# A change to a kernel

A Trainium2 kernel in raw Bass. Each change is traced through the code before it is run; then its result is given, and at the end why.

## The kernel

This version passes the check below. Parts that the changes do not touch are left out, as marked.

~~~python
# ... lines 1 to 4 stand in the diff
from concourse import mybir
def build_program(nc, t, out):
    f32, i32 = mybir.dt.float32, mybir.dt.int32
    ALU, ACT, AX = mybir.AluOpType, mybir.ActivationFunctionType, mybir.AxisListType
    ds = bass.ds
    P = 128
    N, D = t["x"].shape
    E, ED = t["edge_attr_16"].shape
    LAYERS = t["L1_gnn_W1"].shape[0]
    HEADS, DK = t["L0_gnn_rel_att"].shape[:2]
    J = 4
    CHUNK = J * P
    CHUNKS = -(-E // CHUNK)
    EP = CHUNKS * CHUNK
    WINDOWS = -(-N // P)
# ... lines 20 to 22 left out
    STEPS = CHUNKS + WINDOWS - 1
    LAST = STEPS
    assert STEPS % 2 == 0 and CHUNKS % 4 == 0 and WINDOWS % 2 == 1
    RING = 7
    GROUP = 7
# ... lines 28 to 30 left out
    AGGW = D + HEADS + 1
# ... lines 32 to 34 left out
    CHUNK_, SLOT_, WIN_, GROUP_, END_ = (0, 255), (8, 7), (11, 63), (17, 7), (20, 1)
    UNROLL = 4
    BEFORE = 1
    ROWS = 2 * UNROLL
    assert LAST % UNROLL == 0 and GROUP >= UNROLL
    assert CHUNKS <= 255 and RING <= 7 and WINDOWS < 63 and WINDOWS // GROUP < 8
    assert LAST + ROWS <= 2 * P
    HALVES = ((0, 4), (4, 7))
# ... lines 43 to 49 stand in the diff
            return ctx.enter_context(nc.sbuf_tensor(name, shape, dt))
        def pb(name, shape, dt=f32):
            return ctx.enter_context(nc.psum_tensor(name, shape, dt))
        def sem(name):
            return ctx.enter_context(nc.semaphore(name))
        def dram(name, shape, dt=f32):
            return nc.dram_tensor(name, shape, dt).ap()
        src_d = dram("src_padded", (2, EP), i32)
        attr_d = dram("edge_attr_padded", (EP, ED))
        dst_d = dram("dst_padded", (EP,))
        steps_d = dram("step_table_rows", (2 * P,), i32)
        kv_d = dram("kv_rows", (NP, 2 * D))
        tab_d = dram("node_rows", (2, NP, D))
        v_d = dram("value_rows_by_edge", (CHUNKS, P, J * D))
        score_d = dram("scores_by_edge", (EP * HEADS,))
# ... lines 65 to 70 stand in the diff
        sums = sb("sums", [P, max(WINDOWS * AGGW, kv_words)])
        agg = sums[:, 0:WINDOWS * AGGW].rearrange("p (w k) -> p w k", k=AGGW)
        kv_rows = sums[:, 0:kv_words].rearrange("p (s j d) -> p s j d", s=RING, j=J)
        score = sb("score", [P, CHUNKS, FH])
        q_res = sb("q_res", [P, WINDOWS + 1, D])
# ... lines 76 to 78 left out
        ring = rows[:, 0:RING * CHUNK].rearrange("p (s j d) -> p s j d", s=RING, j=J)
        dst_rows = rows[:, 0:RING * CHUNK].rearrange("p (s e) -> p s e", s=RING)
        vals = rows[:, :].rearrange("p (s j k) -> p s j k", s=RING, j=J)
# ... lines 82 to 87 stand in the diff
        gate = sb("gate", [P, 2, J, D])
        group_y = gate[:, :, :, :].rearrange("p u j d -> p (u j) d")[:, 0:GROUP]
        GROUP_WORDS = GROUP * D
        nodes = sb("nodes", [P, 3 * GROUP_WORDS])
# ... lines 92 to 96 left out
        self_t = score_words[:, GROUP_WORDS:2 * GROUP_WORDS]
        node_u = nodes[:, 0:2 * D].rearrange("p (u d) -> p u d", d=D)
        node_t = nodes[:, GROUP_WORDS:GROUP_WORDS + 2 * D].rearrange("p (u d) -> p u d", d=D)
# ... lines 100 to 105 stand in the diff
        group_nmr = sb("group_nmr", [P, GROUP])
# ... lines 107 to 130 left out
        ident = sb("ident", [P, P])
# ... lines 132 to 141 left out
        cf = sb("cf", [P, 3, 2])
        wf = sb("wf", [P, 3, 2])
        div = sb("div", [P, WINDOWS])
        div_i = sb("div_i", [P, WINDOWS], i32)
# ... lines 146 to 151 stand in the diff
        mv = sb("mv", [P, WINDOWS, 2])
# ... lines 153 to 180 left out
        ends = sb("ends", [P, 4, HEADS])
# ... lines 182 to 185 left out
        ps_seg = [pb("ps_seg0", [P, 512]), pb("ps_seg1", [P, 512])]
        ps_big = [pb("ps_big0", [P, 512]), pb("ps_big1", [P, 512])]
        seg_banks = lambda k: ps_seg + ps_big if isinstance(k, int) and k == 1 else ps_seg
        ps_t = [pb("ps_t0", [P, 512]), pb("ps_t1", [P, 512])]
        ps_mm = [pb("ps_mm0", [P, 512]), pb("ps_mm1", [P, 512])]
        numbers = ps_mm[0][:, 0:P]
# ... lines 192 to 199 left out
        lasts_spread = sem("lasts_spread")
# ... lines 201 to 206 stand in the diff
        w_turned = sem("w_turned")
# ... lines 208 to 217 left out
        h0_ready = sem("h0_ready")
# ... lines 219 to 221 left out
        qkv_kept = sem("qkv_kept")
        h0_kept = sem("h0_kept")
# ... lines 224 to 247 left out
        rows_ready = sem("rows_ready")
        onehot_ready = sem("onehot_ready")
# ... lines 250 to 255 left out
        segsum_ready = sem("segsum_ready")
        agg_added = sem("agg_added")
# ... lines 258 to 260 left out
        agg_cleared = sem("agg_cleared")
        agg_zeroed = sem("agg_zeroed")
        gates_added = sem("gates_added")
        msg_ready = sem("msg_ready")
# ... lines 265 to 270 left out
        node_turned = sem("node_turned")
# ... lines 272 to 274 left out
        node_mm2_ready = sem("node_mm2_ready")
# ... lines 276 to 297 left out
        LIN_PASS = CONV_PASS + 2
# ... lines 299 to 304 stand in the diff
        def wait_alone(eng, name, semaphore, value):
            eng.wait_ge(semaphore, value).then_inc(waits_alone[name], 1)
        def one_before(value, count):
            return nc.s_assert_within(value - 1, 0, count - 2, skip_runtime_bounds_check_because="it is inside an If of value != 0")
        class Chain:
            def __init__(self, eng, semaphore, base=0):
                self.eng, self.sem, self.base, self.n = eng, semaphore, base, 0
            def __call__(self, ins, alone=False):
                ins.then_inc(self.sem, 1)
                self.n += 1
                if alone:
                    wait_alone(self.eng, "dve", self.sem, self.base + self.n)
                else:
                    self.eng.wait_ge(self.sem, self.base + self.n)
        load_no = itertools.count()
        class StepRow:
            def __init__(self, rows, at):
                self.rows, self.at = rows, at
            def get(self, field, most, step=0):
                shift, mask = field
                value = (self.rows[self.at + step] >> shift) & mask
                return nc.s_assert_within(value, 0, most, skip_runtime_bounds_check_because="the table holds no more")
            def ends(self, step):
                return (self.rows[self.at + step] >> END_[0]) != 0
        def each_step(eng, name, body, after=None, buffers=2, behind=None, turns=(0, LAST // UNROLL)):
            def load_rows(first):
                regs = [eng.alloc_register(f"{name}_row{i}_{next(load_no)}") for i in range(ROWS)]
                eng.load(regs, steps[0:1, ds(first, ROWS)])
                return [eng.snap(r, donate=True) for r in regs], regs
            def make_turn(i):
                rows_, regs = load_rows(i * UNROLL)
                for n in range(UNROLL):
                    body(i * UNROLL + (n + 1), (n + 1) % buffers, i * (UNROLL // 2) + (n + 1) // 2, StepRow(rows_, n + 1 + BEFORE))
                    if behind is not None and n + 1 in behind:
                        turn_ = StepRow(rows_, UNROLL + BEFORE)
                        with eng.If(turn_.ends(-1 - UNROLL)):
                            behind[n + 1](turn_.get(GROUP_, GROUPS - 1, -1 - UNROLL))
                if after is not None:
                    after(i * UNROLL + UNROLL, StepRow(rows_, UNROLL + BEFORE))
                for r in regs:
                    eng.free_register(r)
            begin, end = turns
            if begin == 0:
                rows_, regs = load_rows(0)
                body(0, 0, 0, StepRow(rows_, BEFORE))
                for r in regs:
                    eng.free_register(r)
            if end - begin == 1:
                make_turn(begin)
            else:
                with engine_loop(eng, begin, end) as i:
# ... lines 356 to 361 stand in the diff
            with engine_loop(eng, 1, WINDOWS // 2) as i:
                body(i * 2, 0, i)
                body(i * 2 + 1, 1, i)
# ... lines 365 to 381 left out
        def is_first(s):
            return isinstance(s, int) and s == 0
# ... lines 384 to 418 left out
        def _(sp):
# ... lines 420 to 460 left out
            sp.dma_start(dst_ch[:, :].rearrange("p (c j) -> p c j", j=J),
                         dst_d.rearrange("(c p j) -> p c j", p=P, j=J)).then_inc(dst_ch_loaded, 16)
            sp.wait_ge(table_made, 1)
# ... lines 464 to 469 stand in the diff
                wait_alone(sp, "sp", qkv_kept, w + 1)
# ... lines 471 to 485 left out
            def load_free(first, count):
                regs = [sp.alloc_register(f"free_at{i}_{next(load_no)}") for i in range(count)]
                sp.load(regs, free_at[0:1, ds(first, count)])
                return [sp.snap(r, donate=True) & 255 for r in regs], regs
            def chunk_pass(k, kind, read_sem, read_base, table=0, also=None):
# ... lines 491 to 522 left out
                wait_alone(sp, "sp", read_sem, read_base)
# ... lines 524 to 535 left out
                def make_turn(turn, half, more=True):
                    early = 0 if isinstance(turn, int) and turn == 1 else 1
                    freed, regs = load_free(turn * RING - (RING + early), RING + early)
                    for r in range(RING):
                        if kind == "scores":
                            wait_alone(sp, "sp", read_sem, freed[early + r])
                            sp.wait_ge(spilled[r], turn * 16).then_inc(slot_free, 1)
                        elif gathers:
                            sp.wait_ge(read_sem, freed[early + r] + read_base).then_inc(slot_free, 1)
                        else:
                            wait_alone(sp, "sp", read_sem, freed[early + r] + read_base)
                        fill(turn * RING + r, r)
                        if kind == "scores":
                            follow(turn, r)
                            if r == 1 and early:
                                wait_alone(sp, "sp", score_added, freed[0])
                                store_scores(turn - 2)
                    if gathers and more:
                        load_idx(turn + 1, 1 - half)
                    for reg in regs:
                        sp.free_register(reg)
# ... lines 557 to 570 left out
            sp.wait_ge(score_added, N_STEP)
# ... lines 572 to 576 left out
            sp.wait_ge(exp_ready, HEADS)
# ... lines 578 to 584 stand in the diff
                one = lambda a: a[ds(l, 1)]
# ... lines 586 to 593 left out
            sp.wait_ge(gates_added, LAYERS * N_STEP)
# ... lines 595 to 599 left out
        def _(pool):
# ... lines 601 to 641 left out
            def gather_pass(k, table, gated=False):
                first = isinstance(k, int) and k == 0
# ... lines 644 to 651 left out
                def body(c, n, pair):
                    half, r = divmod(n, RING)
                    turn = pair * 2 + half
                    if r == 0:
                        pool.wait_ge(idx_loaded[half], (pairs_before + pair + 1) * 16)
                    wait_alone(pool, "pool", slot_free, before * RING + c + 1)
                    for j in range(J):
                        pool.indirect_dma_start(
                            target[:, r, j, :], None, table,
                            bass.IndirectOffsetOnAxis(ap=idx[:, half, r, j:j + 1], axis=0)).then_inc(rows_landed[r], 16)
                        if first:
                            if j == 0 and not (isinstance(c, int) and c < 2):
                                tell_rows((r - 2) % RING, turn if r >= 2 else turn - 1)
                        elif j == J - 2 and not is_first(c):
                            tell_rows((r - 1) % RING, turn if r >= 1 else turn - 1)
# ... lines 667 to 669 left out
            def keep_h(w, u, turn):
                pool.wait_ge(h0_ready, w + 1)
# ... lines 672 to 677 stand in the diff
                wait_alone(pool, "pool", values_landed[r], (turn + 1) * 16)
                nc.gpsimd.tensor_copy(vals[:, r, :, D:D + HEADS],
                                      score[:, ds(c, 1), :].rearrange("p c (j h) -> p (c j) h", h=HEADS))
                nc.gpsimd.tensor_tensor(
# ... lines 682 to 685 left out
                    op=ALU.mult).then_inc(weighted, 1)
# ... lines 687 to 696 left out
        def _(pe):
# ... lines 698 to 772 left out
            def sum_segments(k, s, u, row, width, rhs, ready, ready_at):
                if not (isinstance(k, int) and k == 1):
                    pe.wait_ge(onehot_ready, onehot_no(k, s))
                for sem_, at in zip(ready, ready_at):
                    pe.wait_ge(sem_, at)
                banks = seg_banks(k)
                if len(banks) > 2 and not (isinstance(s, int) and s < len(banks)):
                    pe.wait_ge(agg_added, s - 3)
                for j in range(J):
                    last = nc.tensor.matmul(banks[u % len(banks)][:, 0:width], onehots[:, u, j, :], rhs(j), start=j == 0, stop=j == J - 1)
                last.then_inc(segsum_ready, 1)
# ... lines 784 to 808 left out
            def attend(s, u, turn, row):
                slot = row.get(SLOT_, RING - 1)
                if u % 2 == 0:
                    pe.wait_ge(even_ready, turn + 1)
                else:
                    pe.wait_ge(onehot_ready, N_ONEHOT + turn + 1)
                sum_segments(1, s, u, row, COLS, lambda j: vals[:, ds(slot, 1), j, :].rearrange("p s k -> p (s k)"),
                             (weighted,), (row.get(CHUNK_, CHUNKS - 1) + 1,))
            pe.wait_ge(ones_set, 1)
            for turns in ((0, 1), (1, LAST // UNROLL)):
# ... lines 819 to 824 stand in the diff
                def layer_turn(g):
                    turn_group(n, g, halves_u)
                def layer_hidden(g):
# ... lines 828 to 831 left out
                                         start=True, stop=True).then_inc(node_mm1_ready, 1)
# ... lines 833 to 854 stand in the diff
                k = CONV_PASS + i_conv
                n_conv = sum_no(k)
                def conv_turn(g):
                    turn_group(n_conv, g, halves_u if i_conv < 2 else halves_u + halves_self)
                def conv_sum(g):
                    if i_conv < 2:
                        sum_products(n_conv, g, halves_u, lambda i: [(of_window(group_t, i), w_conv[:, i_conv, :])],
                                     lambda h: wait_alone(pe, "pe", node_t_ready, g * 2 + (n_conv * GROUPS * 2 + h + 2)))
                    else:
# ... lines 864 to 874 stand in the diff
        def _(act):
            act.sem_inc(node_t_ready, 1)
# ... lines 877 to 963 left out
            def copy_group(n, g, copies):
                for m, (to, bank, (a, b)) in enumerate(copies):
                    act.wait_ge(node_turned, (n * GROUPS + g) * 2 + (g * (len(copies) - 2) + (m + 2)))
                    nc.scalar.copy(to[:, a * P:b * P], bank[:, 0:(b - a) * P]).then_inc(node_t_ready, 1)
# ... lines 968 to 983 left out
            def finish_and_store(g):
# ... lines 985 to 991 left out
                act.sem_inc(deviation_used, 1)
# ... lines 993 to 996 left out
            act.sem_inc(deviation_used, 1)
            mark_even(1, 0, 0, 0)
            nc.scalar.copy(agg[:, :, :], zero_col[:, :].rearrange("p (a b) -> p a b", a=1)
                           .to_broadcast([P, WINDOWS, AGGW])).then_inc(agg_zeroed, 1)
            each_step(act, "act", mark, buffers=4, behind={2: lambda g: copy_group(0, g, copies_u), 3: attend_group})
            finish_and_store(GROUPS - 2)
# ... lines 1003 to 1008 stand in the diff
                        act.wait_ge(node_mm1_ready, (l * GROUPS + g) * 2 + (h + 1))
                        nc.scalar.activation(group_h[:, a * P:b * P], ps_t[h][:, 0:(b - a) * P], ACT.Silu,
                                             bias=b1_col[:, 0:1]).then_inc(node_h_ready, 1)
                def layer_store(g):
# ... lines 1013 to 1024 stand in the diff
# ... lines 1025 to 1038 left out
        def _(dve):
# ... lines 1040 to 1130 left out
            slot_f, group_f, end_f = (table_f[:, n, :] for n in range(3))
            divide(cf[:, 0, :], RING, None, slot_f)
# ... lines 1133 to 1138 stand in the diff
            chain(V.scalar_tensor_tensor(tabi[:, :], end_f, float(1 << SLOT_[0]), cf[:, 0, :], ALU.mult, ALU.add))
            dve.sem_inc(table_made, 1)
# ... lines 1141 to 1152 left out
            V.tensor_copy(b_qkv[:, 1:3, :].rearrange("p a d -> p (a d)"), ps_big[1][:, 0:2 * D]).then_inc(w_ready, 1)
# ... lines 1154 to 1240 left out
            V.tensor_copy(ends[:, 2, :], b_e[:, 0, :]).then_inc(ends_ready, 1)
# ... lines 1242 to 1252 left out
            for h in range(HEADS):
                chain(V.scalar_tensor_tensor(b_e[:, :, h], from_left, carry[:, 0, h:h + 1], b_e[:, :, h], ALU.add, ALU.max))
                chain(V.scalar_tensor_tensor(b_e[:, :, h], from_right, carry[:, 1, h:h + 1], b_e[:, :, h], ALU.add, ALU.max))
# ... lines 1256 to 1261 stand in the diff
                                       numbers.rearrange("p (a n) -> p a n", a=1).to_broadcast([P, J, P]),
# ... lines 1263 to 1296 stand in the diff
            def summed(h, banks=ps_t):
                first, end = HALVES[h]
                return banks[h][:, 0:(end - first) * D].rearrange("p (w d) -> p w d", d=D)
            def win(a, w, width=D):
                return a[:, ds(w, 1), 0:width].rearrange("p w d -> p (w d)")
# ... lines 1302 to 1322 left out
            OPS_NORM = OPS_STATISTICS + 1
# ... lines 1324 to 1329 stand in the diff
                                grp(agg, g).rearrange("p w (h d) -> p w h d", d=DK),
                                rden[:, :, :].rearrange("p w (h a) -> p w h a", a=1).to_broadcast([P, GROUP, HEADS, DK]),
                                ALU.mult).then_inc(node_in_ready, 1)
            def add_attention(g):
                wait_alone(dve, "dve", node_mm2_ready, g * 2 + 2)
# ... lines 1335 to 1339 left out
                dve.sem_inc(node_finished, 1)
# ... lines 1341 to 1354 left out
            dve.wait_ge(segsum_ready, sum_no(1) * N_STEP)
            def mark_ahead(s, u, row, n):
                mark_edges(1, s + n, (u + n) % 4, row.get(CHUNK_, CHUNKS - 1, n), row.get(WIN_, WINDOWS, n))
            def attend(s, u, turn, row):
                if is_first(s):
                    mark_ahead(s, u, row, 1)
                if u % 2 == 1:
# ... lines 1362 to 1368 stand in the diff
                with dve.If(row.ends(-1)):
                    g = row.get(GROUP_, GROUPS - 1, -1)
                    wait_alone(dve, "dve", node_turned, g * 2 + 1)
                    wait_alone(dve, "dve", agg_added, s)
                    start_attention(g)
            wait_alone(dve, "dve", agg_zeroed, 1)
# ... lines 1375 to 1380 stand in the diff
                k = l + L1_PASS
                def start_layer(g):
                    do = Chain(dve, group_chain[1], (l * GROUPS + g) * OPS_LAYER)
                    V.tensor_tensor(group_u, grp(h_res, g), grp(agg, g), ALU.add).then_inc(node_in_ready, 1)
# ... lines 1385 to 1387 left out
                def finish_layer(g):
# ... lines 1389 to 1392 left out
                    dve.sem_inc(node_finished, 1)
# ... lines 1394 to 1403 left out
                    with dve.If(l == LAYERS - 1):
# ... lines 1405 to 1407 left out
                        own(V.scalar_tensor_tensor(grp(h_res, g), group_y[:, :, :], 0.0, across(dinv[:, ds(g * GROUP, GROUP)]),
# ... lines 1409 to 1423 stand in the diff
                def start_conv(g):
                    if i < 2:
                        V.tensor_tensor(group_u, grp(h_res, g), grp(agg, g), ALU.add).then_inc(node_in_ready, 1)
# ... lines 1427 to 1429 left out
                def finish_conv(g):
                    do = Chain(dve, group_chain[2 + i], g * OPS_CONV[i])
                    if i == 2:
                        V.tensor_tensor(of_half(x_res, g, 0), of_half(x_res, g, 0), summed(0), ALU.add)
                        V.tensor_tensor(of_half(x_res, g, 1), of_half(x_res, g, 1), summed(1), ALU.add).then_inc(node_finished, 1)
                        wait_alone(dve, "dve", node_finished, sum_no(k) * GROUPS + g + 2)
                        dve.sem_inc(group_done, 1)
                    else:
# ... lines 1438 to 1442 left out
                        dve.sem_inc(node_finished, 1)
                        do(V.tensor_tensor(grp(h_res, g), grp(h_res, g), down(b_conv[:, i, :]), ALU.add), alone=True)
                        if i == 0:
                            V.scalar_tensor_tensor(grp(h_res, g), grp(h_res, g), 0.0, across(dinv[:, ds(g * GROUP, GROUP)]),
                                                   ALU.max, ALU.mult).then_inc(group_done, 1)
                        else:
                            do(V.scalar_tensor_tensor(grp(x_res, g), grp(h_res, g), 0.0, grp(x_res, g), ALU.max, ALU.add),
                               alone=True)
# ... lines 1451 to 1465 stand in the diff
        'L2_gnn_b1', 'L2_gnn_W2', 'L2_gnn_b2', 'L3_gnn_W', 'L3_gnn_W_self']
# ... lines 1467 to 1480 left out
~~~

## The check

Each version is built for the chip and then run in the instruction-level simulator with its race detector on. The run must end, and the outputs must be finite and agree with the reference within bounds. A version can fail by a data race, a semaphore race, a deadlock, NaN or inf, wrong values, a read of memory that it has not written, or a refusal by the build. The simulator fills memory that was never written with NaN and refuses most reads of bytes that still belong to an earlier tile. The race detector takes semaphore waits and drains, with what follows from them, as order. Queue order serves between TensorE's matmuls and transposes, except in the row-tile case below; on another engine it does not order a compute instruction's write after an earlier compute instruction's read, whatever the distance. It also counts as data races, when nothing orders them, two engines on one PSUM bank and 32-partition quadrant, reads included; two matmuls from different row tiles of one tiling mode into one bank and quadrant; and two Pool instructions in which different Q7 cores both read or both write the same 16 partitions, the cores being counted from each operand's start partition. A wait on an engine's compute instruction covers its earlier compute instructions. Most reads of SBUF or PSUM bytes last written under another tensor's name are refused, padding included.

## Change 1, to the kernel above

~~~diff
--- before.py
+++ after.py
@@ -1,4 +1,4 @@
-from contextlib import ExitStack
+from contextlib import ExitStack, contextmanager
 import itertools
 import numpy as np
 import concourse.bass as bass
@@ -43,7 +43,7 @@
     assert HALVES[-1][1] == GROUP
     N_ONEHOT = LAST + 2
     N_STEP = LAST + 1
-    N_AGG = LAST
+    N_AGG = LAST + 1
     ctx = ExitStack()
     with ctx:
         def sb(name, shape, dt=f32):
@@ -65,6 +65,8 @@
         weight_d = dram("weights_by_edge", (EP * HEADS,))
         attr_sorted_d = dram("edge_attr_sorted", (EP, ED))
         gate_d = dram("gates_by_edge", (CHUNKS, P, J * D))
+        words_d = dram("step_words_by_field", (5, 2 * P), i32)
+        away_d = dram("distances_by_step", (2 * P, CHUNK))
         x_res = sb("x_res", [P, WINDOWS, D])
         h_res = sb("h_res", [P, WINDOWS, D])
         kv_words = RING * J * 2 * D
@@ -82,6 +84,18 @@
         gates = q_res[:, :, :].rearrange("p w d -> p (w d)")[:, 0:RING * J * D]\
             .rearrange("p (s j d) -> p s j d", s=RING, j=J)
         assert D == P
+        SUM_, SLOTS_, COUNT_, ENDS_, ENDED_ = range(5)
+        TURNS_ = LAST // UNROLL
+        SUM_WORDS, ROW_WORDS = 8, 12
+        q_flat = q_res[:, :, :].rearrange("p w d -> p (w d)")
+        away_at = RING * J * D
+        sum_words_at = away_at + (LAST + 2) * J
+        row_words_at = sum_words_at + TURNS_ * SUM_WORDS
+        assert row_words_at + TURNS_ * ROW_WORDS <= (WINDOWS + 1) * D
+        away = q_flat[:, away_at:sum_words_at]
+        sum_words = q_flat[0:1, sum_words_at:row_words_at].bitcast(i32).rearrange("a (i n) -> a i n", n=SUM_WORDS)
+        row_words = q_flat[0:1, row_words_at:row_words_at + TURNS_ * ROW_WORDS].bitcast(i32)\
+            .rearrange("a (i n) -> a i n", n=ROW_WORDS)
         onehots = sb("onehots", [P, 4, J, P])
         onehot, msg = onehots[:, 0:2], onehots[:, 2:4]
         onehot_t = onehot
@@ -100,6 +114,8 @@
         w_qkv = nodes[:, 2 * D:5 * D].rearrange("p (a d) -> p a d", d=D)
         b_qkv = nodes[:, GROUP_WORDS + 2 * D:GROUP_WORDS + 5 * D].rearrange("p (a d) -> p a d", d=D)
         dst_flat = nodes[:, 2 * GROUP_WORDS:2 * GROUP_WORDS + FLAT]
+        away_rows = nodes[:, 0:2 * CHUNK].rearrange("p (g e) -> p g e", g=2)
+        assert 2 * CHUNK <= 2 * GROUP_WORDS
         prod = msg[:, 0, :, 0:D]
         part = sb("part", [P, 2, FH])
         apart = sb("apart", [P, 2, J])
@@ -146,6 +162,9 @@
         table_f = sb("table_f", [P, 3, 2])
         pos_f = sb("pos_f", [P, 3, 2])
         tabi = sb("tabi", [P, 2], i32)
+        word = sb("word", [P, 5, 2], i32)
+        chunk_of = sb("chunk_of", [P, 2], i32)
+        base_of = sb("base_of", [P, 2])
         steps = sb("steps", [1, 2 * P], i32)
         ones_row = sb("ones_row", [P, P])
         stats = sb("stats", [P, WINDOWS, 6])
@@ -201,6 +220,13 @@
         table_made = sem("table_made")
         table_stored = sem("table_stored")
         steps_loaded = sem("steps_loaded")
+        words_made = sem("words_made")
+        words_stored = sem("words_stored")
+        words_loaded = sem("words_loaded")
+        away_fetched = sem("away_fetched")
+        away_made = sem("away_made")
+        away_stored = sem("away_stored")
+        away_loaded = sem("away_loaded")
         cleared = sem("cleared")
         params_loaded = sem("params_loaded")
         x_loaded = sem("x_loaded")
@@ -299,6 +325,7 @@
         GATE_TURNS = CHUNKS // UNROLL
         assert CHUNKS % UNROLL == 0 and UNROLL % 2 == 0 and GATE_TURNS < LAST // UNROLL
         sum_no = lambda k: k - 1
+        WORD_LOADS = 11
         N_ODD = LAST // 2 + 1
         onehot_no = lambda k, s: k * N_ONEHOT + s + (1 if isinstance(k, int) and k == 0 else N_ODD - N_ONEHOT + 1)
         GROUPS = WINDOWS // GROUP
@@ -356,6 +383,29 @@
                     make_turn(i)
         def engine_loop(eng, first, end):
             return eng.Fori(first, end)
+        def each_turn(eng, name, table, columns, body, turns=(0, LAST // UNROLL)):
+            def make_turn(i):
+                regs = [eng.alloc_register(f"{name}_word{n}_{next(load_no)}") for n in range(columns.stop - columns.start)]
+                eng.load(regs, table[0:1, ds(i, 1), columns].rearrange("a i n -> a (i n)"))
+                body(i, [eng.snap(r, donate=True) for r in regs])
+                for r in regs:
+                    eng.free_register(r)
+            begin, end = turns
+            if end - begin == 1:
+                make_turn(begin)
+            else:
+                with engine_loop(eng, begin, end) as i:
+                    make_turn(i)
+        @contextmanager
+        def clamped(eng, words, least, most):
+            regs = [eng.alloc_register(f"clamped{n}_{next(load_no)}") for n in range(len(words))]
+            for r, value in zip(regs, words):
+                eng.reg_alu(r, value, least, ALU.max)
+            yield [up_to(eng.snap(r, donate=True), most) for r in regs]
+            for r in regs:
+                eng.free_register(r)
+        def up_to(value, most):
+            return nc.s_assert_within(value, 0, most, skip_runtime_bounds_check_because="the table holds no more")
         def each_window(eng, body):
             body(0, 0, 0)
             body(1, 1, 0)
@@ -464,6 +514,8 @@
             sp.dma_start(steps_d.rearrange("(g p) -> p g", p=P), tabi[:, :]).then_inc(table_stored, 16)
             sp.wait_ge(table_stored, 16)
             sp.dma_start(steps[0:1, :], steps_d.rearrange("(a s) -> a s", a=1)).then_inc(steps_loaded, 16)
+            sp.wait_ge(words_made, 1)
+            sp.dma_start(words_d.rearrange("f (g p) -> p f g", p=P), word[:, :, :]).then_inc(words_stored, 16)
             sp.dma_start(tab_d[1].rearrange("(p w) d -> p (w d)", p=P),
                          score[:, :, :].rearrange("p c k -> p (c k)")[:, 0:WINDOWS * D]).then_inc(table_cleared, 16)
             def store_kv(w, u, turn):
@@ -578,7 +630,31 @@
             sp.dma_start(flat(weight_d), scan_a).then_inc(weights_stored, 16)
             sp.wait_ge(weights_stored, 16)
             sp.dma_start(score[:, 0:RING, :], by_chunk(weight_d)[:, 0:RING, :]).then_inc(first_weights_loaded, 16)
+            def load_words():
+                sp.wait_ge(away_made, 2)
+                sp.dma_start(away_d.rearrange("(g p) e -> p g e", p=P), away_rows[:, :, :]).then_inc(away_stored, 16)
+                sp.wait_ge(words_stored, 16)
+                by_turn = lambda field, first, count: words_d[field:field + 1, first:first + LAST]\
+                    .rearrange("a (i n) -> a i n", n=UNROLL)[:, :, 0:count]
+                for to, source in (
+                    (sum_words[0:1, :, 0:4], by_turn(SUM_, BEFORE, 4)),
+                    (sum_words[0:1, :, 4:5], by_turn(ENDS_, 0, 1)),
+                    (sum_words[0:1, :, 5:6], by_turn(ENDED_, 0, 1)),
+                    (sum_words[0:1, :, 6:7], by_turn(ENDS_, UNROLL, 1)),
+                    (sum_words[0:1, :, 7:8], by_turn(ENDED_, UNROLL, 1)),
+                    (row_words[0:1, :, 0:4], by_turn(SLOTS_, BEFORE + 1, 4)),
+                    (row_words[0:1, :, 4:5], by_turn(SLOTS_, BEFORE + 1 + UNROLL, 1)),
+                    (row_words[0:1, :, 5:9], by_turn(COUNT_, BEFORE + 1, 4)),
+                    (row_words[0:1, :, 9:10], by_turn(COUNT_, BEFORE + 1 + UNROLL, 1)),
+                    (row_words[0:1, :, 10:11], by_turn(ENDS_, 0, 1)),
+                    (row_words[0:1, :, 11:12], by_turn(ENDED_, 0, 1)),
+                ):
+                    sp.dma_start(to, source).then_inc(words_loaded, 16)
+                sp.wait_ge(away_stored, 16)
+                sp.dma_start(away.rearrange("p (s j) -> p s j", j=J),
+                             away_d[BEFORE:BEFORE + LAST + 2, :].rearrange("s (p j) -> p s j", j=J)).then_inc(away_loaded, 16)
             def load_weights():
+                load_words()
                 sp.dma_start(score[:, RING:CHUNKS, :], by_chunk(weight_d)[:, RING:CHUNKS, :]).then_inc(weights_loaded, 16)
             chunk_pass(1, "values", segsum_ready, 0, also=load_weights)
             def layer_loads(l):
@@ -672,6 +748,12 @@
                 nc.gpsimd.tensor_copy(h_res[:, ds(w, 1), :], node_u[:, u:u + 1, :]).then_inc(h0_kept, 1)
             each_window(pool, keep_h)
             gather_pass(0, kv_d)
+            wait_alone(pool, "pool", words_made, 1)
+            wait_alone(pool, "pool", h0_kept, WINDOWS)
+            wait_alone(pool, "pool", qkv_kept, WINDOWS)
+            for g in range(2):
+                pool.indirect_dma_start(away_rows[:, g, :], None, dst_d.rearrange("(c e) -> c e", e=CHUNK),
+                                        bass.IndirectOffsetOnAxis(ap=chunk_of[:, g:g + 1], axis=0)).then_inc(away_fetched, 16)
             pool.wait_ge(first_weights_loaded, 16)
             nc.gpsimd.memset(vals[:, :, :, D + HEADS:COLS], 1.0).then_inc(ones_set, 1)
             def weigh(c, r, turn):
@@ -819,6 +901,9 @@
                 each_step(pe, "pe", attend, buffers=4, behind={1: attend_turn, 2: attend_sum}, turns=turns)
             attend_turn(GROUPS - 1)
             attend_sum(GROUPS - 1)
+            pe.wait_ge(words_loaded, 16 * WORD_LOADS)
+            def chunk_words(tile_, slot, first, count):
+                return tile_.rearrange("p s j d -> p (s j d)")[:, ds(slot + first, count)]
             with pe.Fori(0, LAYERS) as l:
                 k = l + L1_PASS
                 n = l + 1
@@ -833,22 +918,53 @@
                 def layer_sum(g):
                     sum_products(n, g, halves_u, lambda i: [(of_window(group_h, i), w2[:, :])],
                                  lambda h: wait_alone(pe, "pe", node_h_ready, (l * GROUPS + g) * 2 + (h + 1)))
-                def add_gates(s, c, slot, u):
-                    pe.wait_ge(rows_ready, c + sum_no(k) * CHUNKS + 1)
-                    if is_first(s):
-                        wait_alone(pe, "pe", msg_ready, l * N_STEP)
+                add_base = pe.snap(l * N_STEP)
+                def add_gates(slot, u, marked):
+                    for source in (gates, ring):
+                        pe.lower_ap(chunk_words(source, slot, 0, CHUNK))
                     for n, source in enumerate((gates, ring)):
-                        last = nc.tensor.matmul(ps_big[u][:, :], ident[:, :],
-                                                source[:, ds(slot, 1), :, :].rearrange("p s j d -> p (s j d)"),
+                        if n == 1:
+                            pe.wait_ge(onehot_ready, marked)
+                        last = nc.tensor.matmul(ps_big[u][:, :], ident[:, :], chunk_words(source, slot, 0, CHUNK),
                                                 start=n == 0, stop=n == 1)
                     last.then_inc(gates_added, 1)
-                add_gates(0, 0, 0, 0)
-                def edge_layer(s, u, turn, row):
-                    if not (isinstance(s, int) and s == LAST):
-                        add_gates(s + 1, row.get(CHUNK_, CHUNKS - 1, 1), row.get(SLOT_, RING - 1, 1), 1 - u)
-                    sum_segments(k, s, u, row, D, lambda j: msg[:, u, j, 0:D], (msg_ready,), (l * N_STEP + s + 1,))
-                for turns in ((0, LAST // UNROLL - 1), (LAST // UNROLL - 1, LAST // UNROLL)):
-                    each_step(pe, "pe", edge_layer, behind={1: layer_turn, 2: layer_hidden, 3: layer_sum}, turns=turns)
+                def sum_messages(u, told):
+                    pe.wait_ge(msg_ready, told)
+                    for j in range(J):
+                        last = nc.tensor.matmul(ps_seg[u][:, 0:D], onehots[:, u, j, :], msg[:, u, j, 0:D],
+                                                start=j == 0, stop=j == J - 1)
+                    last.then_inc(segsum_ready, 1)
+                row_base = pe.snap(sum_no(k) * CHUNKS)
+                mark_base = pe.snap(onehot_no(k, 0))
+                pe.wait_ge(rows_ready, row_base + 1)
+                wait_alone(pe, "pe", msg_ready, add_base)
+                add_gates(0, 0, mark_base)
+                def first_step(i, words):
+                    with clamped(pe, words[5:6], 1, CHUNKS) as counts:
+                        pe.wait_ge(rows_ready, row_base + counts[0])
+                        add_gates(up_to(words[0], (RING - 1) * CHUNK), 1, mark_base)
+                    sum_messages(0, add_base + 1)
+                each_turn(pe, "pe", row_words, slice(0, 8), first_step, (0, 1))
+                def layer_steps(i, words, more):
+                    told = [pe.compute_val(i * UNROLL + add_base + (n + 1)) for n in range(1, UNROLL + 1)]
+                    marked = [pe.compute_val(i * UNROLL + mark_base + n) for n in range(1, UNROLL + 1)]
+                    steps_to = UNROLL if more else UNROLL - 1
+                    with clamped(pe, words[6:6 + steps_to], 1, CHUNKS) as counts:
+                        landed = [pe.compute_val(row_base + c) for c in counts]
+                    for n in range(1, UNROLL + 1):
+                        u = n % 2
+                        if more or n < UNROLL:
+                            pe.wait_ge(rows_ready, landed[n - 1])
+                            add_gates(up_to(words[n], (RING - 1) * CHUNK), 1 - u, marked[n - 1])
+                        else:
+                            wait_alone(pe, "pe", onehot_ready, marked[n - 1])
+                        sum_messages(u, told[n - 1])
+                        part = {1: layer_turn, 2: layer_hidden, 3: layer_sum}.get(n)
+                        if part is not None:
+                            with pe.If(words[10] != 0), clamped(pe, words[11:12], 0, GROUPS - 1) as group:
+                                part(group[0])
+                for begin, end, more in ((0, TURNS_ - 1, True), (TURNS_ - 1, TURNS_, False)):
+                    each_turn(pe, "pe", row_words, slice(0, 12), lambda i, words: layer_steps(i, words, more), (begin, end))
                 for part in (layer_turn, layer_hidden, layer_sum):
                     part(GROUPS - 1)
             for i_conv in range(3):
@@ -864,11 +980,29 @@
                         sum_products(n_conv, g, halves_u, lambda i: [(of_window(group_t, i), w_conv[:, 2, :]),
                                                                     (of_window(self_t, i), w_conv[:, 3, :])],
                                      lambda h: wait_alone(pe, "pe", node_t_ready, g * 4 + (n_conv * GROUPS * 2 + h + 4)))
-                def convolve(s, u, turn, row):
-                    slot = row.get(SLOT_, RING - 1)
-                    sum_segments(k, s, u, row, D, lambda j: ring[:, ds(slot, 1), j, :].rearrange("p s d -> p (s d)"),
-                                 (), ())
-                each_step(pe, "pe", convolve, behind={1: conv_turn, 2: conv_sum})
+                def sum_rows(slot, u, marked):
+                    pe.wait_ge(onehot_ready, marked)
+                    for j in range(J):
+                        last = nc.tensor.matmul(ps_seg[u][:, 0:D], onehots[:, u, j, :], chunk_words(ring, slot, j * D, D),
+                                                start=j == 0, stop=j == J - 1)
+                    last.then_inc(segsum_ready, 1)
+                pe.wait_ge(rows_ready, n_conv * CHUNKS + 1)
+                sum_rows(0, 0, onehot_no(k, 0))
+                def conv_steps(i, words):
+                    marked = [pe.compute_val(i * UNROLL + onehot_no(k, n)) for n in range(1, UNROLL + 1)]
+                    with clamped(pe, words[5:5 + UNROLL], 1, CHUNKS) as counts:
+                        landed = [pe.compute_val(c + n_conv * CHUNKS) for c in counts]
+                    for n in range(1, UNROLL + 1):
+                        slot = up_to(words[n - 1], (RING - 1) * CHUNK)
+                        pe.wait_ge(rows_ready, landed[n - 1])
+                        for j in range(J):
+                            pe.lower_ap(chunk_words(ring, slot, j * D, D))
+                        sum_rows(slot, n % 2, marked[n - 1])
+                        part = {1: conv_turn, 2: conv_sum}.get(n)
+                        if part is not None:
+                            with pe.If(words[10] != 0), clamped(pe, words[11:12], 0, GROUPS - 1) as group:
+                                part(group[0])
+                each_turn(pe, "pe", row_words, slice(0, 12), conv_steps)
                 conv_turn(GROUPS - 1)
                 conv_sum(GROUPS - 1)
         @block.scalar
@@ -1003,6 +1137,7 @@
             copy_group(0, GROUPS - 1, copies_u)
             finish_and_store(GROUPS - 1)
             nc.scalar.activation(silu_of_zero[:, 1:2], zero_col[:, :], ACT.Silu)
+            act.wait_ge(words_loaded, 16 * WORD_LOADS)
             with act.Fori(0, LAYERS) as l:
                 def hidden(g):
                     for h, (a, b) in enumerate(HALVES):
@@ -1013,12 +1148,23 @@
                     hidden(g)
                     with act.If(g != 0):
                         store_group(l + 1, one_before(g, GROUPS), (l + 1) & 1)
-                def relu(s, u, turn, row):
-                    wait_alone(act, "act", segsum_ready, s + (l + 1) * N_STEP - (0 if is_first(s) else 1))
-                    act.wait_ge(gates_added, l * N_STEP + s + 1)
+                add_base = act.snap(l * N_STEP)
+                def relu(u, added):
+                    act.wait_ge(gates_added, added)
                     nc.scalar.activation(msg[:, u, :, 0:D], ps_big[u][:, :].rearrange("p (j d) -> p j d", d=D), ACT.Relu)\
                         .then_inc(msg_ready, 1)
-                each_step(act, "act", relu, behind={2: lambda g: copy_group(l + 1, g, copies_u), 3: layer_store})
+                def relu_steps(i, words):
+                    added = [act.compute_val(i * UNROLL + add_base + (n + 1)) for n in range(1, UNROLL + 1)]
+                    for n in range(1, UNROLL + 1):
+                        relu(n % 2, added[n - 1])
+                        if n == 2:
+                            with act.If(words[0] != 0), clamped(act, words[1:2], 0, GROUPS - 1) as group:
+                                copy_group(l + 1, group[0], copies_u)
+                        if n == 3:
+                            with act.If(words[0] != 0), clamped(act, words[1:2], 0, GROUPS - 1) as group:
+                                layer_store(group[0])
+                relu(0, add_base + 1)
+                each_turn(act, "act", row_words, slice(10, 12), relu_steps)
                 copy_group(l + 1, GROUPS - 1, copies_u)
                 hidden(GROUPS - 1)
                 store_group(l + 1, GROUPS - 2, (l + 1) & 1)
@@ -1133,6 +1279,14 @@
             for v, group in ((1, end_f), (2, group_f)):
                 divide(wf[:, v, :], GROUP, group, pos_f[:, v, :])
             chain(V.tensor_tensor(end_f, end_f, group_f, ALU.subtract))
+            V.tensor_scalar(word[:, SUM_, :], wf[:, 0, :], float(AGGW), None, ALU.mult)
+            V.tensor_scalar(word[:, SLOTS_, :], slot_f, float(CHUNK), None, ALU.mult)
+            V.tensor_scalar(word[:, COUNT_, :], cf[:, 0, :], 1.0, None, ALU.add)
+            V.tensor_copy(word[:, ENDS_, :], end_f)
+            V.tensor_copy(chunk_of[:, :], cf[:, 0, :])
+            V.tensor_scalar(base_of[:, :], wf[:, 0, :], float(P), None, ALU.mult)
+            V.tensor_copy(word[:, ENDED_, :], group_f).then_inc(words_made, 1)
+            dve.wait_ge(words_made, 1)
             chain(V.scalar_tensor_tensor(end_f, end_f, float(1 << END_[0] - GROUP_[0]), group_f, ALU.mult, ALU.add))
             chain(V.scalar_tensor_tensor(end_f, end_f, float(1 << GROUP_[0] - WIN_[0]), wf[:, 0, :], ALU.mult, ALU.add))
             chain(V.scalar_tensor_tensor(end_f, end_f, float(1 << WIN_[0] - SLOT_[0]), slot_f, ALU.mult, ALU.add))
@@ -1256,6 +1410,10 @@
                 V.tensor_tensor(a_e[:, :, h], score_e[:, :, h], b_e[:, :, h], ALU.subtract).then_inc(shifted, 1)
             dve.wait_ge(shifted, HEADS)
             add_skip(EARLY, GROUPS)
+            dve.wait_ge(away_fetched, 32)
+            for g in range(2):
+                V.tensor_scalar(away_rows[:, g, :], away_rows[:, g, :], base_of[:, g:g + 1], None, ALU.subtract)\
+                    .then_inc(away_made, 1)
             chain(V.tensor_copy(numbers, iota_f[:, :]))
             def mark_edges(k, s, u, c, w):
                 V.scalar_tensor_tensor(onehots[:, u, :, :],
@@ -1263,34 +1421,42 @@
                                        win_base[:, ds(w, 1)],
                                        dst_of(c).rearrange("p (j a) -> p j a", a=1).to_broadcast([P, J, P]),
                                        ALU.add, ALU.is_equal).then_inc(onehot_ready, 1)
-            def begin_pass(k):
-                dve.wait_ge(segsum_ready, sum_no(k) * N_STEP)
-                wait_alone(dve, "dve", agg_cleared, sum_no(k) * GROUPS)
-                if isinstance(k, int):
-                    dve.wait_ge(rows_ready, sum_no(k) * CHUNKS + 1)
-                mark_edges(k, 0, 0, 0, 0)
-            def mark_next(k, s, u, row):
-                if isinstance(k, int):
-                    dve.wait_ge(rows_ready, row.get(CHUNK_, CHUNKS - 1, 1) + (sum_no(k) * CHUNKS + 1))
-                mark_edges(k, s + 1, 1 - u, row.get(CHUNK_, CHUNKS - 1, 1), row.get(WIN_, WINDOWS, 1))
-            def add_previous(k, s, u, row, width):
-                dve.wait_ge(agg_added, s - 1 + sum_no(k) * N_AGG)
-                mine = win(agg, row.get(WIN_, WINDOWS - 1, -1), width)
-                V.tensor_tensor(mine, mine, seg_banks(k)[(u - 1) % len(seg_banks(k))][:, 0:width], ALU.add).then_inc(agg_added, 1)
-            def update_groups(k, start, finish, halves=2):
-                n = sum_no(k)
+            def mark_step(at, u):
+                V.scalar_tensor_tensor(onehots[:, u, :, :],
+                                       numbers.rearrange("p (a n) -> p a n", a=1).to_broadcast([P, J, P]), 0.0,
+                                       away[:, ds(at, J)].rearrange("p (j a) -> p j a", a=1).to_broadcast([P, J, P]),
+                                       ALU.add, ALU.is_equal).then_inc(onehot_ready, 1)
+            def sum_pass(k, start, finish, halves=2):
+                n_ = sum_no(k)
+                base = dve.snap(n_ * N_STEP)
+                wait_alone(dve, "dve", agg_cleared, n_ * GROUPS)
+                dve.wait_ge(segsum_ready, base)
+                mark_step(0, 0)
+                mark_step(J, 1)
                 def end_group(g):
-                    wait_alone(dve, "dve", node_mm2_ready, (n * GROUPS + g) * 2 + 2)
+                    wait_alone(dve, "dve", node_mm2_ready, (n_ * GROUPS + g) * 2 + 2)
                     finish(g)
-                def after(s, row):
-                    with dve.If(row.ends(-1 - UNROLL)):
-                        end_group(row.get(GROUP_, GROUPS - 1, -1 - UNROLL))
-                    with dve.If(row.ends(-1)):
-                        g = row.get(GROUP_, GROUPS - 1, -1)
-                        wait_alone(dve, "dve", node_turned, (n * GROUPS + g) * 2 + (g * (halves - 2) + 1))
-                        wait_alone(dve, "dve", agg_added, s + n * N_AGG)
+                def steps_of(i, words):
+                    upto = [dve.compute_val(i * UNROLL + base + n) for n in range(UNROLL + 1)]
+                    for n in range(1, UNROLL + 1):
+                        mine = sums[:, ds(up_to(words[n - 1], (WINDOWS - 1) * AGGW), D)]
+                        at = i * (UNROLL * J) + (n + 1) * J
+                        dve.wait_ge(agg_added, upto[n - 1])
+                        dve.lower_ap(mine)
+                        dve.lower_ap(away[:, ds(at, J)])
+                        dve.wait_ge(segsum_ready, upto[n])
+                        V.tensor_tensor(mine, mine, ps_seg[(n - 1) % 2][:, 0:D], ALU.add).then_inc(agg_added, 1)
+                        mark_step(at, (n + 1) % 2)
+                    with dve.If(words[4] != 0), clamped(dve, words[5:6], 0, GROUPS - 1) as group:
+                        end_group(group[0])
+                    with dve.If(words[6] != 0), clamped(dve, words[7:8], 0, GROUPS - 1) as group:
+                        g = group[0]
+                        wait_alone(dve, "dve", node_turned, (n_ * GROUPS + g) * 2 + (g * (halves - 2) + 1))
+                        wait_alone(dve, "dve", agg_added, upto[UNROLL])
                         start(g)
-                return after, lambda: end_group(GROUPS - 1)
+                each_turn(dve, "dve", sum_words, slice(0, 8), steps_of)
+                end_group(GROUPS - 1)
+                dve.sem_inc(agg_added, 1)
             def of_half(a, g, h):
                 first, end = HALVES[h]
                 return a[:, ds(g * GROUP + first, end - first), :]
@@ -1324,6 +1490,7 @@
             OPS_ATT = 1 + OPS_STATISTICS
             def start_attention(g):
                 do = Chain(dve, att_chain, g * 2)
+                wait_alone(dve, "dve", away_stored, 16)
                 do(V.tensor_scalar(rden[:, :, :], agg[:, ds(g * GROUP, GROUP), D:D + HEADS], 1e-30, None, ALU.max), alone=True)
                 do(V.reciprocal(rden[:, :, :], rden[:, :, :]), alone=True)
                 V.tensor_tensor(group_u.rearrange("p w (h d) -> p w h d", d=DK),
@@ -1362,7 +1529,9 @@
                     mark_ahead(s, u, row, 2)
                 if not is_first(s):
                     dve.wait_ge(segsum_ready, s)
-                    add_previous(1, s, u, row, AGGW)
+                    dve.wait_ge(agg_added, s - 1)
+                    mine = win(agg, row.get(WIN_, WINDOWS - 1, -1), AGGW)
+                    V.tensor_tensor(mine, mine, seg_banks(1)[(u - 1) % len(seg_banks(1))][:, 0:AGGW], ALU.add).then_inc(agg_added, 1)
             def after_attend(s, row):
                 with dve.If(row.ends(-1 - UNROLL)):
                     finish_attention(row.get(GROUP_, GROUPS - 1, -1 - UNROLL))
@@ -1375,6 +1544,9 @@
             each_step(dve, "dve", attend, after_attend, buffers=4, behind={3: add_attention})
             add_attention(GROUPS - 1)
             finish_attention(GROUPS - 1)
+            dve.sem_inc(agg_added, 1)
+            dve.wait_ge(words_loaded, 16 * WORD_LOADS)
+            dve.wait_ge(away_loaded, 16)
             inverse_root(chain, dinv[:, :], agg[:, :, D + HEADS], 1.0, root_all[:, 0, :], root_all[:, 1, :])
             OPS_LAYER, OPS_RESIDUAL = OPS_STATISTICS + 4, 1 + OPS_NORM + 1
             with dve.Fori(0, LAYERS) as l:
@@ -1409,15 +1581,7 @@
                                                    ALU.max, ALU.mult), alone=True)
                         assert own.n == OPS_RESIDUAL
                     dve.sem_inc(group_done, 1)
-                begin_pass(k)
-                def edge_layer(s, u, turn, row):
-                    dve.wait_ge(segsum_ready, sum_no(k) * N_STEP + s)
-                    if not is_first(s):
-                        add_previous(k, s, u, row, D)
-                    mark_next(k, s, u, row)
-                after, end_last = update_groups(k, start_layer, finish_layer)
-                each_step(dve, "dve", edge_layer, after)
-                end_last()
+                sum_pass(k, start_layer, finish_layer)
             OPS_CONV = (2, 3 + OPS_NORM, 0)
             for i in range(3):
                 k = CONV_PASS + i
@@ -1451,15 +1615,7 @@
                             normalise(do, x_res, g)
                             V.tensor_scalar(grp(h_res, g), group_y[:, :, :], 0.0, None, ALU.max).then_inc(group_done, 1)
                     assert do.n == OPS_CONV[i]
-                begin_pass(k)
-                def convolve(s, u, turn, row):
-                    dve.wait_ge(segsum_ready, sum_no(k) * N_STEP + s)
-                    if not is_first(s):
-                        add_previous(k, s, u, row, D)
-                    mark_next(k, s, u, row)
-                after, end_last = update_groups(k, start_conv, finish_conv, 2 if i < 2 else 4)
-                each_step(dve, "dve", convolve, after)
-                end_last()
+                sum_pass(k, start_conv, finish_conv, 2 if i < 2 else 4)
 _INS = ['x', 'src', 'dst', 'edge_attr_16', 'L0_gnn_Wk', 'L0_gnn_bk', 'L0_gnn_Wq', 'L0_gnn_bq', 'L0_gnn_Wv', 'L0_gnn_bv',
         'L0_gnn_Wa', 'L0_gnn_ba', 'L0_gnn_rel_att', 'L0_gnn_rel_msg', 'L0_gnn_rel_pri', 'L0_gnn_skip', 'L1_gnn_We',
         'L1_gnn_be', 'L1_gnn_W1', 'L1_gnn_b1', 'L1_gnn_W2', 'L1_gnn_b2', 'L1_gnn_gamma', 'L1_gnn_beta', 'L2_gnn_W1',
~~~

### Trace

1. The diff, hunk by hunk.
- `N_AGG` becomes `LAST + 1`.
- New DRAM `words_d`, `away_d`.
- Views `away`, `sum_words`, `row_words` inside `q_res`, behind `gates`.
- View `away_rows` on `nodes[:, 0:2*CHUNK]`.
- Tiles `word`, `chunk_of`, `base_of`; seven semaphores; `WORD_LOADS = 11`.
- Helpers `each_turn`, `clamped`, `up_to`.
- SP stores `word`; `load_words` stores `away_rows` and loads 11 word slices and `away`.
- Pool gathers `dst_d` rows into `away_rows`.
- PE layer and conv passes rewritten over `row_words`.
- ACT `relu` loses its `segsum_ready` wait.
- DVE makes the words, subtracts `base_of`; `sum_pass` replaces `begin_pass`, `mark_next`, `add_previous`, `update_groups`; `agg_added` gains one increment per pass.

2. Sizes. `WINDOWS*AGGW` tables, `WINDOWS < 63`, odd, and groups of 7 suggest WINDOWS = 49; the input shapes are not printed. With 49, `q_res` has 6400 words, `away_at` = 3584, and (LAST+2)*4 + 20*LAST/4 = 9*LAST + 8 <= 2816 holds for any LAST <= 248. `2*CHUNK` = 1024 <= 1792. New tiles add under 100 bytes per partition. Both asserts close.

3. The `word` chain on DVE. `end_f` is read by the `ENDS_` copy and rewritten by the next `chain`. The last copy carries `.then_inc(words_made, 1)` and `dve.wait_ge(words_made, 1)` follows, which covers the earlier reads. SP and Pool both wait `words_made` before reading `word` and `chunk_of`.

4. Gather into `away_rows`. Its bytes are `node_u` and most of `w_qkv` (columns 256 to 640). Pool waits `h0_kept` and `qkv_kept` at WINDOWS, so the node-phase users are finished. The index `chunk_of` is `cf[:, 0, :]` for all 256 table rows, and `dst_d` viewed as `(c e)` has only CHUNKS rows. Can padding rows hold -1 or CHUNKS? `clamped(..., 1, CHUNKS)` on COUNT = c+1 clamps from below only, which hints at low raw values, yet `cf[:, 0, :]` is packed unshifted under mask 255 in `tabi`. The lines making `cf` are left out; this stays open.

5. Later users of `nodes`. DVE waits `away_fetched` at 32 (two DMAs), subtracts, increments `away_made` to 2. SP waits 2 and stores. `start_attention` writes `group_u` only after `wait_alone(dve, "dve", away_stored, 16)`. `group_t` is written by ACT after `node_turned`, which follows `node_in_ready` and so that wait. Does `away_made` come early enough? It precedes the attention pass, and `load_words` runs as `also` inside pass 1; no cycle shows in the printed lines.

6. Writes into `q_res`. `load_words` comes after `exp_ready` and `score_added` at N_STEP on SP, so q reads are over. All reads use views of `q_res`, one name. Words loaded: `sum_words` 0 to 7; `row_words` 0 to 11; PE reads `slice(0, 12)`, all written. `words_loaded` has 11 DMAs and is waited only at 176. The widest source slice ends at 6 + LAST <= 256, since LAST <= 248.

7. The shape of those DMAs. `by_turn(ENDS_, 0, 1)` is `[1, TURNS_, 4][:, :, 0:1]`: one 4-byte element per turn, stride 4. The Trainium skill, page "DMA: Bandwidth & Descriptors", says such a pattern lowers to one descriptor per element; at most 62 descriptors, legal on the chip. The `word` store `f (g p) -> p f g` has last stride 128, ten elements per partition, and the same lowering applies. Whether the builder refuses is not shown.

8. Word indexing. Table row = step + 1. SUM turn i, word n-1 is row 1+4i+n-1, step 4i+n-1: the step added at s = 4i+n. Correct. `words[4]` is row 4i, old `ends(-1-UNROLL)` = 5-5 = 0; `words[6]` is row 4i+4, old index 4. SLOTS word m is step 4i+m+1: conv uses `words[n-1]` = step s, layer uses `words[n]` = step s+1, with counts `words[5+..]` and `words[6+..]` matching. `away` entry s is row s+1, read at `(s+1)*J` up to s+1 = LAST+1; LAST+2 entries exist.

9. Counts of `onehot_ready`. `sum_pass` marks 2 + LAST = N_ONEHOT per pass, as before. Mark s raises it to `onehot_no(k, s)`. `agg_added`: attention LAST + 1, each pass LAST + 1, so pass n_ starts at `base`; add at s waits base+s-1: s=1 waits base, s=LAST waits base+LAST-1. Consistent. The bare `dve.sem_inc(agg_added, 1)` follows `end_group`; the last group's `wait_alone(agg_added, upto[UNROLL])` has seen the final add, so values cannot be met by the wrong increment, provided the last group ends at row LAST, as the passing structure needs.

10. Onehot and PSUM order, conv. DVE at s waits segsum base+s (sum s-1 done), adds from `ps_seg[(s-1)%2]`, marks s+1 into buffer (s-1)%2: safe. PE sum s+1 waits mark s+1, which covers the add before it, so the bank is free. At pass start `segsum_ready >= base` frees both buffers. But buffer 1: the previous pass's last mark (LAST+1, odd) wrote buffer 1 and the new `mark_step(J, 1)` writes it again; buffer 0 was written by mark LAST. Are these writes ordered? `end_group` waits `node_mm2_ready` and `finish` chains with waits on later DVE instructions, which cover earlier ones; for conv i=2 nothing follows.

11. Layer pass, `msg` and `relu`. ACT relu s writes `msg[u]`, read by sum s-2, and now waits only `gates_added` base+s+1. PE issues add_gates(s) after sum(s-2) in step s-1, and matmuls complete in order, so that increment covers the read. For s=0 and 1 the previous layer's sums precede likewise. `ps_big[u]` rewrite: add_gates(s+1) overwrites the bank relu(s-1) read; PE waited `msg_ready` for s-1 in sum(s-1), earlier. For s=0, `wait_alone(msg_ready, add_base)`; this covers step 1 too.

12. Layer pass, onehot waits. Step s waits `marked` = mark_base+s inside add_gates(s+1), before sum s; the last step uses `wait_alone`. `first_step` waits mark_base for sum 0. Deadlock check: of the sums, mark s needs sum s-2 only. Fine. The `told` values are add_base+s+1, matching relu s.

13. Slot reuse. SP frees `ring` and `gates` slots by `read_sem` counts; `gates_added` and `segsum_ready` still rise N_STEP per pass at the same steps: 1 + 1 + (LAST-1) = LAST+1 for the layer. DVE no longer waits `rows_ready` in conv, but PE waits it itself with `landed`. DVE now reads `away`, not the destination tiles.

14. Registers. PE's layer turn holds 12 words, 4 `told`, 4 `marked`, 4 `landed`, 4 clamped, 3 bases, loop counters and address temporaries. `landed` is computed inside `clamped` and used after the free, but as separate values. The Trainium skill does not say how many registers an engine has, nor the limit for a 12-register `load`; earlier loads took 8.

15. Values. Old test: n + win_base[w] == dst; new: n == dst - w*128, equal if `win_base` is -... rather +w*128, as `numbers + win_base` equals dst. Agreement holds, given `dst_d` is sorted in place before the gather; those lines are left out.

16. Weighing. No printed line gives a certain fault. Open are build limits (steps 7, 14), then index range (step 4). The riskiest new access is relu's write to `msg` without `segsum_ready`, closed by `act.wait_ge(gates_added, added)` through matmul order. The forecast is a pass, with a build refusal the main alternative.

Verdict before the run: it passes the check (chance of passing: 52 in 100).

### Result

The version passed the check. It also gave the right result on a Trainium2 chip.

## Why change 1 passed

A near version failed with a data race:

~~~text
RaceCondition: Single-core race (core 0)
WRITE(nodes) without proper synchronization with prior op READ(nodes) which is Pool instruction #73, but this WRITE is only synchronized with Pool instructions through #71. The current op is SDMA packets on SWDGE queue 0 (qPoolDynamic) engines 0,1,2,3,4,5,6,7,8,9,10,11,12,13,14,15 (#784 on engine 0).
Prior Instruction I-2317 :  PL TensorCopy wait:S[h0_ready]>=49 out=[dt.float32@h_res_set+6144:[[6272, 128], [1, 128]]] in=[dt.float32@nodes_set:[[2688, 128], [1, 128]]]  update:S[h0_kept]++1
[cut]
~~~

From that version to this one (the hunks that bear on the fault; 8 others are left out):

~~~diff
--- before.py
+++ after.py
@@ -743,6 +749,7 @@
             each_window(pool, keep_h)
             gather_pass(0, kv_d)
-            pool.wait_ge(words_made, 1)
-            pool.wait_ge(qkv_kept, WINDOWS)
+            wait_alone(pool, "pool", words_made, 1)
+            wait_alone(pool, "pool", h0_kept, WINDOWS)
+            wait_alone(pool, "pool", qkv_kept, WINDOWS)
             for g in range(2):
                 pool.indirect_dma_start(away_rows[:, g, :], None, dst_d.rearrange("(c e) -> c e", e=CHUNK),
~~~

The easiest place to break was the Pool gather into `away_rows`, which is `nodes[:, 0:2 * CHUNK]`. It covers `node_u` (columns 0 to 255), which `keep_h` reads in `nc.gpsimd.tensor_copy(h_res[:, ds(w, 1), :], node_u[:, u:u + 1, :]).then_inc(h0_kept, 1)`. The line that keeps it right is `wait_alone(pool, "pool", h0_kept, WINDOWS)`, placed before the two `indirect_dma_start` calls.

The near version waited only on `words_made` and `qkv_kept`. Its message names the prior read: I-2317, a Pool TensorCopy from `nodes` into `h_res_set+6144` with `update:S[h0_kept]++1`. That is window 48 (6144 / 128), the last of 49, reading columns 0 to 127. The write is a SWDGE DMA into `nodes`, likely the `g = 0` gather, which covers columns 0 to 511. It was synchronized through Pool instruction #71, and the read is #73.

The original kernel had no such gather, so the copy needed no wait there. The near version on a chip: not run. All of `gather_pass(0, kv_d)` lies between the copy and the gather, so harm there is unclear.

The trace in hindsight. Step 4 decided it by naming the `h0_kept` wait at WINDOWS; the message confirms step 2's guess of 49. Step 16 ranked relu's write to `msg` as the riskiest new access, but the fault shown lies at the gather.

Step 4 says the bytes are "`node_u` and most of `w_qkv`". They cover all of `w_qkv` (256 to 639) and `node_t` up to column 1023.

Step 10 asked whether the buffer rewrites are ordered and answered with the waits inside `finish`, which cover earlier DVE instructions. Sum LAST reads buffer 0, so `dve.wait_ge(segsum_ready, base)` orders mark LAST; no sum reads mark LAST+1 in buffer 1, but those waits, printed in `finish_conv` and partly left out in `finish_layer`, cover that write. The clean run settles the left-out part, the build limits (steps 7, 14) and the `chunk_of` range for these inputs.

Steps 4, 5, 6, 13 and 15 rested on left-out lines.

To carry over. When a new DMA writes into a view of an existing tile, list every earlier reader of those columns, including compute instructions on the engine that issues the DMA. Check that waits or drains, with what follows from them, order the last reader on each engine before the issuing engine starts the DMA; a wait on that reader's semaphore at its final count is one way.
